# A change to a kernel

A Trainium2 kernel in raw Bass. Each change is traced through the code before it is run; then its result is given, and at the end why.

## The inputs

From the reference program:

~~~python
kernel_name = 'mk_hybrid_d1_jaxref_r4_6d0092'
~~~

The reference program's inputs, by name, type and shape:

~~~text
L0_attn_a_x: float32 [16, 512, 256]
L0_attn_a_Wq: float32 [256, 256]
L0_attn_a_Wk: float32 [256, 256]
L0_attn_a_Wv: float32 [256, 256]
L0_attn_a_Wo: float32 [256, 256]
L0_attn_b_Wq: float32 [8, 256, 32]
L0_attn_b_bq: float32 [8, 32]
L0_attn_b_Wk: float32 [8, 256, 32]
L0_attn_b_bk: float32 [8, 32]
L0_attn_b_Wv: float32 [8, 256, 32]
L0_attn_b_bv: float32 [8, 32]
L0_attn_b_Wc2q: float32 [8, 32, 8]
L0_attn_b_bc2q: float32 [8, 8]
L0_attn_b_Wo: float32 [256, 256]
L0_attn_b_bo: float32 [256]
L0_attn_b_g1: float32 [256]
L0_attn_b_beta1: float32 [256]
L0_attn_b_g2: float32 [256]
L0_attn_b_beta2: float32 [256]
L0_attn_b_W1: float32 [256, 1024]
L0_attn_b_b1: float32 [1024]
L0_attn_b_Wm: float32 [1024, 8]
L0_attn_b_bm: float32 [8]
L0_attn_b_Wqo: float32 [8, 1024]
L0_attn_b_bqo: float32 [1024]
L0_attn_b_W2: float32 [1024, 256]
L0_attn_b_b2: float32 [256]
L0_ffn_w_gate: float32 [704, 256]
L0_ffn_w_up: float32 [704, 256]
L0_ffn_w_down: float32 [256, 704]
~~~

## The kernel

This version passes the check below. Parts that the changes do not touch are left out, as marked.

~~~python
import concourse.bass as bass
from concourse import mybir
from contextlib import ExitStack
FP32 = mybir.dt.float32
FP16 = mybir.dt.float16
FP32R = mybir.dt.float32r
ALU = mybir.AluOpType
ACT = mybir.ActivationFunctionType
AX = mybir.AxisListType
P = 128
SEQS, SEQ, H = 16, 512, 256
TILES = SEQ // P
KC = H // P
LN_EPS = 1e-5
def x_tile(xs, s, t):
    return xs[:, bass.ds(s, 1), t, :].rearrange("p a h -> p (a h)")
def wait(eng, sem, value):
    if not isinstance(value, int) or value > 0:
        eng.wait_ge(sem, value)
A_GROUPS = 16
A_AFTER_SWITCH = 12
A_STRIDE = 22
A_NEAR = 32
A_FAR = 16
A_REST = A_FAR + A_NEAR
# ... lines 26 to 45 left out
def attention_a(nc, s_passed, xs, ident, consts, x_in, w_q, w_k, w_v, w_o, masks):
    front = len(A_SIDE_FRONT)
    ctx = ExitStack()
    with ctx:
        def sb(name, shape, dt=FP32):
            return ctx.enter_context(nc.sbuf_tensor("a_" + name, shape, dt))
        def pb(name, shape):
            return ctx.enter_context(nc.psum_tensor("a_" + name, shape, FP32))
        def sem(name):
            return ctx.enter_context(nc.semaphore("a_" + name))
# ... lines 56 to 61 left out
        mv = sb("mv", [P, TILES, 2])
        vare = sb("vare", [P, TILES])
        rstd = sb("rstd", [P, TILES])
        xh = sb("xh", [P, TILES, H])
# ... lines 66 to 75 left out
        inv_sums = sb("inv_sums", [P, TILES, 8])
        rec = sb("rec", [P, 2, TILES, P])
# ... lines 78 to 87 left out
        s_ln = sem("ln_statistics")
        s_var = sem("variance_ready")
        s_rstd = sem("rstd_ready")
        s_xh = sem("xh_ready")
# ... lines 92 to 103 left out
        s_inv = sem("inverse_sums_ready")
        s_rec = sem("reciprocal_ready")
        s_rsb = sem("rsb_ready")
        s_o = sem("out_moved")
# ... lines 108 to 160 left out
        def _(sp):
# ... lines 162 to 169 left out
            def place(s, job):
# ... lines 171 to 175 left out
                for b, h in enumerate(((0, 0, 1), (0, 1, 0))[i]):
                    for e in range(2):
                        frm = part[64 * e:64 * e + 64, i, h, 0:(A_WIDE if job == "K1" else SEQ)].bitcast(FP32)
                        at = slice(64 * e + 16 * b, 64 * e + 16 * b + 16)
                        to = (wide_k if c else stack_k)[at, :, :] if i else stack_q[at, e, c, :, :]
# ... lines 181 to 184 left out
            def place_rest(s):
# ... lines 186 to 189 left out
                for t in range(TILES - 1):
                    rows = [r for r in range(A_STRIDE - 1, A_FAR * A_STRIDE, A_STRIDE) if r // P == t]
# ... lines 192 to 213 left out
        def _(pool):
# ... lines 215 to 219 left out
            def rstd_of(s):
                pool.wait_ge(s_var, s + 1)
                pool.tensor_tensor(out=rstd[:], in0=vare[:], in1=consts[:, 0:TILES],
                                   op=ALU.pow).then_inc(s_rstd, 1)
# ... lines 224 to 227 left out
        def _(dve):
            def statistics(s):
                wait(dve, s_x, (s + 1) * 16)
                for t in range(TILES):
                    dve.bn_stats(out=stats[:, t, :], in_=x_tile(xs, s, t)).then_inc(s_ln, 1)
                dve.wait_ge(s_ln, s * 9 + 4)
                dve.sem_inc(s_passed, 1)
                for t in range(TILES):
                    dve.bn_aggr(out=mv[:, t, :], in_=stats[:, t, :]).then_inc(s_ln, 1)
                dve.wait_ge(s_ln, s * 9 + 8)
                dve.tensor_scalar(out=vare[:], in0=mv[:, :, 1], scalar1=LN_EPS, scalar2=None,
                                  op0=ALU.add).then_inc(s_var, 1)
            def normalise(s):
                dve.wait_ge(s_rstd, s + 1)
                for t in range(TILES):
                    dve.tensor_scalar(out=xh[:, t, :], in0=x_tile(xs, s, t), scalar1=mv[:, t, 0:1],
                                      scalar2=rstd[:, t:t + 1], op0=ALU.subtract, op1=ALU.mult)\
                       .then_inc(s_xh, 1)
                dve.sem_inc(s_ln, 1)
            def move_side(s, order, job):
# ... lines 248 to 258 left out
                elif job[0] == "V":
                    if s is None and c == 0:
                        dve.wait_ge(s_zero, 1)
                    src = side[:].rearrange("p (a e d) -> p a e d", e=2, d=16)
# ... lines 263 to 274 left out
            def mask_max(s, n, j):
# ... lines 276 to 281 left out
                dve.tensor_tensor_reduce(out=probs[:, n % 2, j, 0:keys(n)], in0=mask_of(n), in1=score[j][:, 0:keys(n)],
                                         scale=-1.0, scalar=3.0e38, op0=ALU.add, op1=ALU.min,
# ... lines 284 to 290 left out
            def reciprocals(s, c):
# ... lines 292 to 294 left out
                src = inv_sums[:].rearrange("p t h -> p (t h)").unsqueeze(2).to_broadcast([P, 8 * TILES, 16])
# ... lines 296 to 331 left out
        def _(act):
# ... lines 333 to 350 left out
            def exps(s, n, j):
# ... lines 352 to 355 left out
                act.activation(probs[:, n % 2, j, 0:keys(n)], probs[:, n % 2, j, 0:keys(n)], ACT.Exp,
                               bias=negmax[:, n, j:j + 1], scale=-1.0,
# ... lines 358 to 380 left out
        def _(pe):
# ... lines 382 to 427 left out
            def turn_head(s, n, j):
                pe.wait_ge(s_prob, s * 64 + 4 * n + j + 1)
                wait(pe, (s_mv_v, s_mv_a)[j % 2], s * 32 + 2 * n + j // 2)
                for u in range(chunks(n)):
                    rows = A_REST if narrow(n) and u else P
# ... lines 433 to 467 left out
B_HEADS, HD, NQ, FF = 8, 32, 8, 1024
# ... lines 469 to 488 left out
def prepare(nc, ident, wguT, wdT, a, w, front):
# ... lines 490 to 493 left out
    with ctx:
        def sb(name, shape, dt=FP32):
            return ctx.enter_context(nc.sbuf_tensor("w_" + name, shape, dt))
        def pb(name, shape):
            return ctx.enter_context(nc.psum_tensor("w_" + name, shape, FP32))
        def sem(name):
            return ctx.enter_context(nc.semaphore("w_" + name))
# ... lines 501 to 525 left out
        bias = pb("bias", [P, 16])
# ... lines 527 to 534 left out
        s_inv = sem("inverse_ready")
# ... lines 536 to 544 left out
        turns = []
# ... lines 546 to 569 left out
        def _(pool):
# ... lines 571 to 575 left out
            def scale(i):
# ... lines 577 to 651 left out
            dve.tensor_tensor(out=w["rows"][:, 4, :], in0=row1[:], in1=w["rows"][:, 4, :], op=ALU.add)
            dve.tensor_tensor(out=w["rows"][:, 5, :], in0=row2[:], in1=w["rows"][:, 5, :], op=ALU.add).then_inc(s_mv, 1)
# ... lines 654 to 726 left out
class XFront:
    LN = 2 * TILES + 2
    def __init__(self, nc, tiles, ctx, tag, s_passed, consts, x_of, loads):
        def sb(name, shape, dt=FP32):
            return tiles.enter_context(nc.sbuf_tensor(f"{tag}_{name}", shape, dt))
        def sem(name):
            return ctx.enter_context(nc.semaphore(f"{tag}_{name}"))
        self.x_of, self.loads, self.consts = x_of, loads, consts
        self.stats = sb("stats", [P, TILES, 6])
        self.mv = sb("mv", [P, TILES, 2])
        self.vare = sb("vare", [P, TILES])
        self.rstd = sb("rstd", [P, TILES])
        self.nmean = sb("nmean", [P, TILES])
        self.shift = sb("shift", [P, TILES])
        self.xh = sb("xh", [P, TILES * H])
# ... lines 742 to 749 left out
        self.s_xh = sem("x_standardised")
        self.s_ln = sem("norm_steps")
        self.s_var = sem("variance_ready")
        self.s_rstd = sem("rstd_ready")
# ... lines 754 to 756 left out
        self.s_xr = sem("x_marked")
# ... lines 758 to 772 left out
    def pool_scale(self, pool, s):
        wait(pool, self.s_xT, 4 * s)
        pool.wait_ge(self.s_xnq, s + 1)
        pool.tensor_tensor(out=blocks(self.xq[:]), in0=blocks(self.x_mark[:]), in1=spread(self.x_nscale[:], XB),
                           op=ALU.mult).then_inc(self.s_xq, 1)
    def vector_norm(self, dve, s):
        if self.loads:
            dve.wait_ge(self.s_x, 16 * s + 16)
        for t in range(TILES):
            dve.bn_stats(out=self.stats[:, t, :], in_=self.x_of(s)[:, t, :]).then_inc(self.s_ln, 1)
        dve.wait_ge(self.s_ln, s * self.LN + TILES)
        dve.sem_inc(self.s_passed, 1)
        for t in range(TILES):
            dve.bn_aggr(out=self.mv[:, t, :], in_=self.stats[:, t, :]).then_inc(self.s_ln, 1)
        dve.wait_ge(self.s_ln, s * self.LN + 2 * TILES)
        wait(dve, self.s_rstd, 2 * s)
        dve.tensor_scalar(out=self.nmean[:], in0=self.mv[:, :, 0], scalar1=-1.0, scalar2=None, op0=ALU.mult)
        dve.tensor_scalar(out=self.vare[:], in0=self.mv[:, :, 1], scalar1=LN_EPS, scalar2=None,
                          op0=ALU.add).then_inc(self.s_var, 1)
    def vector_scales(self, dve, s):
        wait(dve, self.s_xq, s)
        dve.wait_ge(self.s_xh, TILES * s + TILES)
        dve.tensor_reduce(out=self.x_amax[:], in_=blocks(self.xh[:]), axis=AX.X, op=ALU.max,
                          apply_absolute_value=True).then_inc(self.s_ln, 1)
        dve.wait_ge(self.s_ln, s * self.LN + 2 * TILES + 1)
        dve.tensor_scalar(out=self.x_nscale[:], in0=self.x_amax[:], scalar1=-SIXTH, scalar2=-SCALE_MIN,
                          op0=ALU.mult, op1=ALU.min)
        dve.tensor_scalar(out=self.x_amax[:], in0=self.x_amax[:], scalar1=SIXTH * TIE_DOWN, scalar2=SCALE_MIN,
                          op0=ALU.mult, op1=ALU.max).then_inc(self.s_ln, 1)
        dve.wait_ge(self.s_ln, s * self.LN + 2 * TILES + 2)
        dve.reciprocal(out=self.x_inv[:], in_=self.x_amax[:]).then_inc(self.s_xinv, 1)
    def vector_round(self, dve, s):
        dve.wait_ge(self.s_xu, s + 1)
        dve.wait_ge(self.s_xmag, s + 1)
        dve.scalar_tensor_tensor(out=self.x_mark[:], in0=self.x_mag[:], scalar=FLOOR, in1=self.xu[:],
                                 op0=ALU.max, op1=ALU.add).then_inc(self.s_xr, 1)
        dve.wait_ge(self.s_xr, s + 1)
        dve.scalar_tensor_tensor(out=self.x_mark[:], in0=self.x_mag[:], scalar=FLOOR, in1=self.x_mark[:],
                                 op0=ALU.max, op1=ALU.subtract).then_inc(self.s_xnq, 1)
    def scalar_standard(self, act, s):
        act.wait_ge(self.s_rstd, 2 * s + 2)
        wait(act, self.s_xu, s)
        for t in range(TILES):
            act.activation(self.xh[:, t * H:(t + 1) * H], self.x_of(s)[:, t, :], ACT.Identity,
                           bias=self.shift[:, t:t + 1], scale=self.rstd[:, t:t + 1]).then_inc(self.s_xh, 1)
    def scalar_magnitude(self, act, s):
        act.wait_ge(self.s_xu, s + 1)
        act.activation(self.x_mag[:], self.xu[:], ACT.Abs, scale=GROW).then_inc(self.s_xmag, 1)
def ffn(nc, tag, front, ident, wguT, wdT, x_from, x_to, kept):
# ... lines 822 to 825 left out
    with ctx:
        def sb(name, shape, dt=FP32):
            return ctx.enter_context(nc.sbuf_tensor(f"{tag}_{name}", shape, dt))
        def pb(name, shape):
            return ctx.enter_context(nc.psum_tensor(f"{tag}_{name}", shape, FP32))
        def sem(name):
            return ctx.enter_context(nc.semaphore(f"{tag}_{name}"))
# ... lines 833 to 858 left out
        s_inv = sem("inverse_ready")
# ... lines 860 to 870 left out
        def has(q):
            return not isinstance(q, int) or q < SEQS
# ... lines 873 to 891 left out
        def _(sp):
# ... lines 893 to 902 left out
            for dst, src in kept:
                sp.dma_start(dst, src).then_inc(s_out, 16)
# ... lines 905 to 913 left out
            sp.wait_ge(s_out, 16 * (SEQS + len(kept)))
        @block.gpsimd
        def _(pool):
# ... lines 917 to 919 left out
            def divide(s, t):
                T, i = tile(s, t), t % 2
                pool.wait_ge(s_inv, T + 1)
                pool.tensor_tensor(out=blocks(hu[:, i, :]), in0=blocks(hid[:, i, :]), in1=spread(inv[:, i, :], NB),
                                   op=ALU.mult).then_inc(s_hu, 1)
            def scale(s, t):
# ... lines 926 to 929 left out
                pool.tensor_tensor(out=blocks(hq[:, i, 0:INNER]), in0=blocks(h_mark[:, i, :]),
                                   in1=spread(nscale[:, t, :], NB), op=ALU.mult).then_inc(s_hq, 1)
# ... lines 932 to 947 left out
        def _(dve):
            def front_low(s, t):
                dve.wait_ge(s_xhi, 4 * s + t + 1)
                at = slice(t * P, (t + 1) * P)
                dve.tensor_tensor(out=xqT[:, 1, :, at], in0=xT_bank[:, 0:H].rearrange("p (k c) -> p k c", k=KC),
                                  in1=xqT[:, 0, :, at], op=ALU.subtract).then_inc(s_xTm, 1)
            def hidden(s, t):
# ... lines 955 to 960 left out
                dve.tensor_tensor(out=hid[:, i, :].rearrange("p (a b) -> p a b", a=2),
                                  in0=silu[:, i, :].rearrange("p (a b) -> p a b", a=2),
                                  in1=up[:, :, both], op=ALU.mult).then_inc(s_hid, 1)
# ... lines 964 to 967 left out
                dve.tensor_scalar(out=nscale[:, t, :], in0=amax[:, i, :], scalar1=-SIXTH, scalar2=-SCALE_MIN,
                                  op0=ALU.mult, op1=ALU.min)
                dve.tensor_scalar(out=amax[:, i, :], in0=amax[:, i, :], scalar1=SIXTH * TIE_DOWN, scalar2=SCALE_MIN,
                                  op0=ALU.mult, op1=ALU.max).then_inc(s_h, 1)
                dve.wait_ge(s_h, 2 * T + 2)
                dve.reciprocal(out=inv[:, i, :], in_=amax[:, i, :]).then_inc(s_inv, 1)
            def round_hidden(s, t):
# ... lines 975 to 979 left out
                dve.scalar_tensor_tensor(out=h_mark[:, i, :], in0=h_mag[:, i, :], scalar=FLOOR, in1=hu[:, i, :],
                                         op0=ALU.max, op1=ALU.add).then_inc(s_hr, 1)
                dve.wait_ge(s_hr, T + 1)
                dve.scalar_tensor_tensor(out=h_mark[:, i, :], in0=h_mag[:, i, :], scalar=FLOOR, in1=h_mark[:, i, :],
                                         op0=ALU.max, op1=ALU.subtract).then_inc(s_nq, 1)
            def residual(s, t):
                T = tile(s, t)
                dve.wait_ge(s_y, T + 1)
                dve.tensor_tensor(out=front.x_of(s)[:, t, :], in0=y_bank[:, 0:H], in1=front.x_of(s)[:, t, :],
                                  op=ALU.add).then_inc(s_add, 1)
            def body(s):
                for n, t, behind in slots(s):
# ... lines 992 to 995 left out
                    if behind(3):
                        residual(*behind(3))
# ... lines 998 to 1010 left out
        def _(act):
# ... lines 1012 to 1022 left out
            def magnitude(s, t):
# ... lines 1024 to 1027 left out
                act.activation(h_mag[:, t % 2, :], hu[:, t % 2, :], ACT.Abs, scale=GROW).then_inc(s_mag, 1)
# ... lines 1029 to 1104 left out
            front_turn(0, 0)
            front_turn(0, 1)
            run(pe, body)
B_GROUPS = 8
B_SLOTS = 16
# ... lines 1110 to 1115 stand in the diff
    (1, 3, "N0", "S", 1),
    (2, 2, "z0", "S", -1),
    (3, 2, "z1", "S", -1),
    (5, 0, "G0", "S", 1),
    (5, 2, "R0", "S", 0),
    (6, 2, "m0", "S", -1),
# ... lines 1122 to 1133 left out
    (14, 3, "xT0", "T1", 2),
    (15, 1, "xT1", "S", 2),
]
B_OFFSET = {name: off for _, _, name, _, off in B_JOBS}
B_BANK = {name: bank for _, _, name, bank, _ in B_JOBS}
def has(q):
    return not isinstance(q, int) or 0 <= q < SEQS
# ... lines 1141 to 1148 left out
def b_bodies(engine, body, loop_from):
    for s in range(-2, loop_from):
        body(s)
    for s in range(loop_from, SEQS - 2):
        body(s)
    for s in range(SEQS - 2, SEQS + 1):
        body(s)
def attention_b(nc, s_passed, ident, consts, w, u, kept, front, x_from, x_to):
    ctx = ExitStack()
    with ctx:
        def sb(name, shape, dt=FP32):
            return ctx.enter_context(nc.sbuf_tensor("b_" + name, shape, dt))
        def pb(name, shape):
            return ctx.enter_context(nc.psum_tensor("b_" + name, shape, FP32))
        def sem(name):
            return ctx.enter_context(nc.semaphore("b_" + name))
        G1, BETA1, G2, BETA2, ROW1, ROW2 = range(6)
        def row(i):
            return w["rows"][:, i, :].unsqueeze(1).to_broadcast([P, TILES, H])
        xin = sb("xin", [P, TILES, H])
        xres = sb("xres", [P, TILES, H])
        stats = sb("stats", [P, 3, TILES, 6])
# ... lines 1171 to 1178 stand in the diff
        zT = sb("zT", [P, KC, SEQ])
        base = sb("base", [P, SEQ])
        n2 = sb("n2", [P, 64])
        rn = sb("rn", [P, 64])
        rn8 = sb("rn8", [P, TILES * P])
        square = rn8
        hi = sb("hi", [P, SEQ], FP16)
        lo = sb("lo", [P, SEQ], FP16)
        units = sb("units", [96, 2, B_HEADS, SEQ], FP16)
# ... lines 1188 to 1192 left out
        inv_sums = sb("inv_sums", [P, TILES, 4])
        rec = sb("rec", [P, TILES, P])
        pT = sb("pT", [P, 2, 4, TILES, P])
        rsb = rec[:].rearrange("p t c -> p (t c)")
        oT = sb("oT", [P, 2, SEQ])
        x1 = sb("x1", [P, TILES, H])
        x2 = sb("x2", [P, TILES, H])
        qm = sb("qm", [P, TILES, NQ])
        th = sb("th", [P, TILES, NQ])
        turns = sb("turns", [P, TILES, NQ])
        whole = sb("whole", [P, TILES, NQ])
        qe = sb("qe", [P, TILES, NQ])
        qeT = zT[0:NQ, 0, :]
# ... lines 1206 to 1208 left out
        spare = pb("spare", [P, SEQ])
        bank = {"S": spare[:], "T0": turned[0][:].rearrange("p t c -> p (t c)"),
                "T1": turned[1][:].rearrange("p t c -> p (t c)")}
        s_xin = sem("xin_loaded")
        s_xres = sem("xres_loaded")
# ... lines 1214 to 1220 stand in the diff
        s_job = sem("side_ready")
        s_free = {b: sem(f"side_free_{b}") for b in bank}
        s_sq = sem("squares_ready")
        s_rn = sem("inverse_norms_ready")
        s_rn8 = sem("inverse_norms_spread")
# ... lines 1226 to 1236 left out
        s_turn = sem("probs_turned")
        s_mv_v = sem("turned_moved_by_vector")
        s_mv_a = sem("turned_moved_by_scalar")
        s_pv = sem("pv_done")
# ... lines 1241 to 1248 stand in the diff
        s_m = sem("middle_steps")
        s_th = sem("tanh_ready")
# ... lines 1251 to 1257 stand in the diff
            eng.wait_ge(s_job, b_count(s, None, job))
        def freed(eng, s, job):
            eng.wait_ge(s_free[B_BANK[job]], b_count(s, B_BANK[job], job))
        block = ctx.enter_context(nc.Block())
        @block.sync
        def _(sp):
            def one(ap, q):
                return ap.rearrange("s (t p) h -> p (s t) h", p=P)[:, bass.ds(q * TILES, TILES), :]
            def load_next(q):
                wait(sp, s_xh, 4 * q)
                sp.dma_start(xin[:], one(x_from, q)).then_inc(s_xin, 16)
# ... lines 1269 to 1274 left out
            def place_units(q):
# ... lines 1276 to 1278 left out
                for src, blocks_ in ((hi, ((0, 0), (0, 1), (1, 0), (1, 2))), (lo, ((0, 2), (0, 3), (1, 1), (1, 3)))):
                    if src is lo:
                        sp.wait_ge(s_ulo, q + 1)
                    for i, b in blocks_:
                        sp.dma_start(units[NQ * b:NQ * (b + 1), i, :, :], src[64 * i:64 * i + 64, :]).then_inc(s_qs, 16)
            def place(s, c):
                freed(sp, s, f"K{c}")
# ... lines 1286 to 1291 left out
            def body(s):
# ... lines 1293 to 1303 left out
                if s == SEQS - 1:
                    sp.wait_ge(s_turn, 32 * s + 16)
                    sp.sem_inc(s_passed, 1)
                    for dst, src in kept:
                        sp.dma_start(dst, src).then_inc(s_kept, 16)
# ... lines 1309 to 1312 left out
            store_x(SEQS - 1)
            sp.wait_ge(s_kept, 16 * len(kept))
            sp.wait_ge(s_store, 16 * SEQS)
        @block.gpsimd
# ... lines 1317 to 1327 stand in the diff
            def low_part(q):
                pool.wait_ge(s_uhi, q + 1)
                tt(out=lo[:], in0=base[:], in1=hi[:], op=ALU.subtract).then_inc(s_ulo, 1)
            def add_row1(s):
                pool.wait_ge(s_xh, 4 * (s + 1) + 4)
                if has(s):
# ... lines 1334 to 1388 stand in the diff
                for t in range(TILES):
# ... lines 1390 to 1405 stand in the diff
                steady(x1, s, 1)
            def statistics2(s):
# ... lines 1408 to 1430 stand in the diff
                side, done = bank[B_BANK[job]], s_free[B_BANK[job]]
                pair = side.rearrange("p (a h) -> p a h", a=2)
                d = slice(2 * c, 2 * c + 2)
                ready(dve, s, job)
                if job == "z1":
                    dve.tensor_copy(zT[:, 1, :], side).then_inc(done, 1)
                elif job == "B0":
                    wait(dve, s_ulo, q)
                    dve.tensor_scalar(out=base[:], in0=side, scalar1=w["bqk"][:], scalar2=None,
                                      op0=ALU.add).then_inc(done, 1)
                elif job == "N0":
                    dve.tensor_scalar(out=n2[:], in0=side[:, 0:64], scalar1=NORM2_MIN, scalar2=None,
                                      op0=ALU.max).then_inc(done, 1)
                elif job == "G0":
                    dve.tensor_tensor(out=base[:], in0=base[:], in1=side, op=ALU.mult).then_inc(done, 1)
                elif job[0] in "QK":
                    i = "QK".index(job[0])
                    dve.wait_ge(s_hi, 4 * q + 2 * c + i + 1)
                    dve.scalar_tensor_tensor(out=part[:, i, 1, :], in0=side, scalar=w[("bq", "bk")[i]][:, c:c + 1],
                                             in1=part[:, i, 0, :], op0=ALU.add, op1=ALU.subtract).then_inc(done, 1)
                elif job[0] == "y":
                    dve.wait_ge(s_xr, q + 1)
                    wait(dve, s_row2, q)
                    dve.tensor_tensor(out=x1[:, d, :], in0=pair, in1=xr[:, d, :], op=ALU.add).then_inc(done, 1)
                elif job == "m0":
                    dve.tensor_tensor(out=qm[:], in0=side[:, 0:TILES * NQ].rearrange("p (t q) -> p t q", q=NQ),
                                      in1=w["bm"][:].unsqueeze(1).to_broadcast([P, TILES, NQ]),
                                      op=ALU.add).then_inc(done, 1)
                elif job == "t0":
                    dve.tensor_copy(qeT, side[0:NQ, :]).then_inc(done, 1)
                else:
                    dve.wait_ge(s_row2, q + 1)
                    dve.tensor_tensor(out=x2[:, d, :], in0=pair, in1=x2[:, d, :], op=ALU.add).then_inc(done, 1)
            def move_out(s, c):
# ... lines 1465 to 1475 stand in the diff
                dve.scalar_tensor_tensor(out=u[:, g, d, :], in0=u[:, g, d, :], scalar=10.0, in1=score[:, d, :],
                                         op0=ALU.add, op1=ALU.mult).then_inc(s_u, 1)
            def total_max(s, n, j):
                dve.wait_ge(s_score, 32 * s + 4 * n + j + 1)
# ... lines 1480 to 1482 left out
                dve.tensor_tensor_reduce(out=u[:, n, j, :], in0=u[:, n, j, :], in1=score[:, j, :], scale=-0.05, scalar=3.0e38,
                                         op0=ALU.add, op1=ALU.min, accum_out=negmax[:, n, j:j + 1]).then_inc(s_mask, 1)
            def move_turned(s, n, j):
                dve.wait_ge(s_turn, 32 * s + 4 * n + j + 1)
                wait(dve, s_pv, 8 * s + n - 1)
# ... lines 1488 to 1497 stand in the diff
                for n in range(B_SLOTS):
                    for j in range(4):
                        if has(s) and n < B_GROUPS:
                            total_max(s, n, j)
                        if has(s) and 1 <= n <= B_GROUPS and j in (0, 2):
                            move_turned(s, n - 1, j)
                        if has(s + 1) and n >= B_GROUPS and j in (0, 2):
                            cosine_term(s + 1, n - B_GROUPS, j // 2)
# ... lines 1506 to 1523 stand in the diff
                                front.vector_norm(dve, 0)
                        if (n, j) == (0, 0) and s == SEQS:
                            front.vector_scales(dve, 0)
                        if (n, j) == (5, 0) and s == SEQS:
# ... lines 1528 to 1532 left out
        def _(act):
            def move_side(s, job):
                c = int(job[-1])
                q = s + B_OFFSET[job]
                side, done = bank[B_BANK[job]], s_free[B_BANK[job]]
                if job == "B0":
                    freed(act, s, job)
                    act.activation(square[:], base[:], ACT.Square).then_inc(s_sq, 1)
                    return
                if job == "G0":
                    freed(act, s, job)
# ... lines 1544 to 1547 left out
                if job[:2] == "xT":
                    act.activation(xT[:, c, :], side, ACT.Copy).then_inc(done, 1)
                elif job == "z0":
                    act.activation(zT[:, 0, :], side, ACT.Copy).then_inc(done, 1)
                elif job[0] in "QK":
                    i = "QK".index(job[0])
                    wait(act, s_placed, 96 * (2 * q + c))
                    act.activation(part[:, i, 0, :], side, ACT.Identity,
                                   bias=w[("bq", "bk")[i]][:, c:c + 1]).then_inc(s_hi, 1)
                elif job[0] == "V":
                    act.activation(v[:, 2 * c:2 * c + 2, :], side.rearrange("p (a h) -> p a h", a=2),
                                   ACT.Copy).then_inc(done, 1)
                else:
                    wait(act, s_o, s * 2 + c)
                    act.activation(rsb, side, ACT.Copy).then_inc(done, 1)
            def tanh_of(s):
                freed(act, s, "m0")
                act.activation(th[:], qm[:], ACT.Tanh).then_inc(s_th, 1)
# ... lines 1566 to 1585 stand in the diff
                if has(q - 1):
                    act.wait_ge(s_turn, 32 * (q - 1) + 4 * g + 2 * k + 2)
                act.activation(u[:, g, d, :], score[:, d, :], ACT.Sin, scale=PI_IN).then_inc(s_sin, 1)
            def exps(s, n, j):
                c, t = group(n)
                act.wait_ge(s_mask, 32 * s + 4 * n + j + 1)
                if t == 0 and j == 0:
                    wait(act, s_rec, s * 2 + c - 1)
                act.activation(u[:, n, j, :], u[:, n, j, :], ACT.Exp, bias=negmax[:, n, j:j + 1], scale=-1.0,
# ... lines 1595 to 1599 left out
            MOVES = {(1, 1): "B0", (2, 3): "z0", (5, 1): "G0", (5, 3): "R0", (8, 3): "Q0", (9, 3): "R1", (10, 0): "K0", (13, 0): "V0",
                     (13, 2): "V1", (14, 0): "Q1", (14, 2): "K1", (15, 0): "xT0", (15, 2): "xT1"}
            def body(s):
                for n in range(B_SLOTS):
                    for j in range(4):
                        if has(s) and n < B_GROUPS:
                            exps(s, n, j)
                        if has(s + 1) and n >= B_GROUPS and j in (0, 2):
# ... lines 1608 to 1615 stand in the diff
                        if (n, j) == (7, 1) and has(s - 1):
# ... lines 1617 to 1628 stand in the diff
        @block.tensor
        def _(pe):
            mm = nc.tensor.matmul
            def do_side(s, job):
                c = int(job[-1])
# ... lines 1634 to 1637 left out
                if b != "S":
                    turned_before = 16 * (min(s, SEQS - 1) + 1 if isinstance(s, int) else s + 1)
                    wait(pe, (s_mv_v, s_mv_a)[int(b[1])], turned_before)
                if job[:2] == "xT" or job[0] == "z":
                    src = xh if job[0] == "x" else x1
                    if job[0] == "x":
                        pe.wait_ge(s_xh, 4 * q + 4)
                    else:
                        pe.wait_ge(s_x1, 2 * q + 2)
                    for t in range(TILES):
                        m = nc.tensor.transpose(side[:, t * P:(t + 1) * P], src[:, t, c * P:(c + 1) * P], ident[:])
                elif job[0] in "QKB":
                    if job == "B0":
                        freed(pe, s - 1, "xT0")
                        freed(pe, s - 1, "xT1")
                    m_w = {"Q": w["wq"], "K": w["wk"], "B": w["wqk"]}[job[0]]
                    for k2 in range(KC):
# ... lines 1655 to 1659 left out
                elif job[0] == "G":
                    pe.wait_ge(s_rn8, q + 1)
                    for t in range(TILES):
                        m = nc.tensor.transpose(side[:, t * P:(t + 1) * P], rn8[:, t * P:(t + 1) * P], ident[:])
# ... lines 1664 to 1669 left out
                elif job[0] == "R":
                    pe.wait_ge(s_rec, s * 2 + c + 1)
                    for t in range(TILES):
                        m = nc.tensor.transpose(side[:, t * P:(t + 1) * P], rec[:, t, :], ident[:])
                elif job[0] == "y":
                    pe.wait_ge(s_o, s * 2 + 2)
# ... lines 1676 to 1680 left out
                elif job[0] == "m":
                    freed(pe, s, "z1")
                    for t in range(TILES):
                        for k2 in range(KC):
                            m = mm(side[:, NQ * t:NQ * (t + 1)], zT[:, k2, t * P:(t + 1) * P], w["wm"][:, k2, :],
                                   start=k2 == 0, stop=k2 == KC - 1)
                elif job[0] == "t":
                    pe.wait_ge(s_qe, q + 1)
                    for t in range(TILES):
                        m = nc.tensor.transpose(side[0:NQ, t * P:(t + 1) * P], qe[:, t, :], ident[:])
                else:
                    freed(pe, s, "t0")
# ... lines 1693 to 1725 left out
            def weigh(s, n):
# ... lines 1727 to 1729 left out
                if t == 0:
                    wait(pe, s_o, s * 2 + c)
                if n == 0:
                    freed(pe, s - 1, "V0")
                    freed(pe, s - 1, "V1")
                for t2 in range(TILES):
                    for j in range(4):
                        h = HD * (4 * c + j)
                        m = mm(out_acc[32 * j:32 * j + 32, t * P:(t + 1) * P], v[:, t2, h:h + HD],
# ... lines 1739 to 1758 left out
def setup(nc, ident, consts):
    ctx = ExitStack()
    with ctx:
# ... lines 1762 to 1764 left out
        def _(pool):
            pool.memset(ident[:], 0.0).then_inc(s_i, 1)
            pool.memset(consts[:], -0.5).then_inc(s_i, 1)
# ... lines 1768 to 1770 left out
def program(nc, a, out):
    kept_gu = nc.dram_tensor("kept_gu", [P, 2, KC, 2 * INNER], FP32, kind="Internal").ap()
    kept_d = nc.dram_tensor("kept_d", [P, IC, H], FP32, kind="Internal").ap()
    x_before_b = nc.dram_tensor("x_before_b", [SEQS, SEQ, H], FP32, kind="Internal").ap()
    x_after_b = nc.dram_tensor("x_after_b", [SEQS, SEQ, H], FP32, kind="Internal").ap()
    with ExitStack() as whole:
        ident = whole.enter_context(nc.sbuf_tensor("ident", [P, P], FP32))
        consts = whole.enter_context(nc.sbuf_tensor("consts", [P, 8], FP32))
        s_passed = whole.enter_context(nc.semaphore("waits_passed"))
        with nc.sbuf_tensor("b_u", [P, B_GROUPS, 4, SEQ], FP32) as u:
            pass
        with ExitStack() as over_u:
# ... lines 1783 to 1786 left out
            front2 = XFront(nc, over_u, whole, "f2", s_passed, consts, lambda s: later[0][:, s - 1, :, :] if s else x0[:], True)
        xs = whole.enter_context(nc.sbuf_tensor("xs", [P, SEQS, TILES, H], FP32))
        setup(nc, ident, consts)
        attention_a(nc, s_passed, xs, ident, consts, a["x"], a["a_wq"], a["a_wk"], a["a_wv"], a["a_wo"], a["masks"])
        with ExitStack() as half:
            w = b_weights(lambda name, shape: half.enter_context(nc.sbuf_tensor("b_" + name, shape, FP32)))
            with ExitStack() as own:
                wguT = own.enter_context(nc.sbuf_tensor("f1_wguT", [P, 2, KC, 2 * INNER], FP32R))
                wdT = own.enter_context(nc.sbuf_tensor("f1_wdT", [P, IC, H], FP32))
                front = XFront(nc, own, own, "f1", s_passed, consts, lambda s: xs[:, s, :, :], False)
# ... lines 1797 to 1803 left out
def layouts(np, inputs):
# ... lines 1805 to 1843 left out
    rows = np.stack([b["g1"], b["beta1"], b["g2"], b["beta2"], b["bo"], b["b2"]])
# ... lines 1845 to 1877 left out
~~~

## The check

Each version is built for the chip and then run in the instruction-level simulator with its race detector on. The run must end, and the outputs must be finite and agree with the reference within bounds. A version can fail by a data race, a semaphore race, a deadlock, NaN or inf, wrong values, a read of memory that it has not written, or a refusal by the build. The simulator fills memory that was never written with NaN and refuses most reads of bytes that still belong to an earlier tile.

## Change 1, to the kernel above

~~~diff
--- before.py
+++ after.py
@@ -1110,6 +1110,7 @@
 PI_IN = 3.1415895
 TWO_PI_IN = 6.283185
 NORM2_MIN = 1e-30
+B_LN_STEPS = 20
 ROUND = 1.5 * 2.0 ** 23
 B_JOBS = [
     (0, 3, "B0", "S", 1),
@@ -1171,8 +1172,8 @@
         mv = sb("mv", [P, 3, TILES, 2])
         vare = sb("vare", [P, 3, TILES])
         rstd = sb("rstd", [P, 3, TILES])
-        nmean = sb("nmean", [P, 3, TILES])
-        shift = sb("shift", [P, 3, TILES])
+        nmean = sb("nmean", [P, TILES])
+        squares = sb("squares", [P, TILES, H])
         xh = sb("xh", [P, TILES, H])
         xr = sb("xr", [P, TILES, H])
         xT = sb("xT", [P, KC, SEQ])
@@ -1214,7 +1215,6 @@
         s_store = sem("x_stored")
         s_kept = sem("kept_weights_back")
         s_ln = [sem(f"norm_steps{k}") for k in range(3)]
-        s_var = [sem(f"variance_ready{k}") for k in range(3)]
         s_rstd = [sem(f"rstd_ready{k}") for k in range(3)]
         s_xh = sem("xh_ready")
         s_xr = sem("residual_input_ready")
@@ -1241,8 +1241,6 @@
         s_inv = sem("inverse_sums_ready")
         s_rec = sem("reciprocal_ready")
         s_o = sem("out_moved")
-        s_nrm1 = sem("normalised1_ready")
-        s_nrm2 = sem("normalised2_ready")
         s_x1 = sem("x1_ready")
         s_x2 = sem("x2_ready")
         s_row2 = sem("row2_added")
@@ -1251,7 +1249,6 @@
         s_cos = sem("cosine_ready")
         s_qe = sem("middle_ready")
         s_add = sem("residual_added")
-        s_standard = (s_xh, s_nrm1, s_nrm2)
         def group(n):
             return n // TILES, n % TILES
         def ready(eng, s, job):
@@ -1317,11 +1314,59 @@
         def _(pool):
             tt = pool.tensor_tensor
             def rstd_of(q, k):
-                pool.wait_ge(s_var[k], q + 1)
-                wait(pool, s_standard[k], TILES * q)
+                pool.wait_ge(s_ln[k], 2 * TILES * (q + 1))
+                pool.tensor_scalar(out=vare[:, k, :], in0=mv[:, k, :, 1], scalar1=LN_EPS, scalar2=None,
+                                   op0=ALU.add).then_inc(s_rstd[k], 1)
+                pool.wait_ge(s_rstd[k], 2 * q + 1)
                 tt(out=rstd[:, k, :], in0=vare[:, k, :], in1=consts[:, 0:TILES], op=ALU.pow).then_inc(s_rstd[k], 1)
-                pool.wait_ge(s_rstd[k], 2 * q + 1)
-                tt(out=shift[:, k, :], in0=nmean[:, k, :], in1=rstd[:, k, :], op=ALU.mult).then_inc(s_rstd[k], 1)
+            def summed(src, out, done):
+                width = H // 2
+                while width:
+                    to = out.unsqueeze(2) if width == 1 else squares[:, :, 0:width]
+                    tt(out=to, in0=src[:, :, 0:width], in1=src[:, :, width:2 * width], op=ALU.add).then_inc(s_ln[0], 1)
+                    done += 1
+                    pool.wait_ge(s_ln[0], done)
+                    src, width = squares, width // 2
+                return done
+            def centre(q):
+                pool.wait_ge(s_xin, 16 * q + 16)
+                done = summed(xin, nmean[:], B_LN_STEPS * q)
+                pool.tensor_scalar(out=nmean[:], in0=nmean[:], scalar1=-1.0 / H, scalar2=None,
+                                   op0=ALU.mult).then_inc(s_ln[0], 1)
+                pool.wait_ge(s_ln[0], done + 1)
+                for t in range(TILES):
+                    m = pool.tensor_scalar(out=xin[:, t, :], in0=xin[:, t, :], scalar1=nmean[:, t:t + 1], scalar2=None,
+                                           op0=ALU.add)
+                m.then_inc(s_ln[0], 1)
+            def variance(q):
+                done = B_LN_STEPS * q + 10
+                pool.wait_ge(s_ln[0], done)
+                tt(out=squares[:], in0=xin[:], in1=xin[:], op=ALU.mult).then_inc(s_ln[0], 1)
+                pool.wait_ge(s_ln[0], done + 1)
+                done = summed(squares, vare[:, 0, :], done + 1)
+                pool.tensor_scalar(out=vare[:, 0, :], in0=vare[:, 0, :], scalar1=1.0 / H, scalar2=LN_EPS, op0=ALU.mult,
+                                   op1=ALU.add).then_inc(s_ln[0], 1)
+                pool.wait_ge(s_ln[0], done + 1)
+                tt(out=rstd[:, 0, :], in0=vare[:, 0, :], in1=consts[:, 0:TILES], op=ALU.pow).then_inc(s_rstd[0], 1)
+            def normalise(q):
+                pool.wait_ge(s_rstd[0], q + 1)
+                if q > 0:
+                    freed(pool, q - 3, "xT0")
+                    freed(pool, q - 3, "xT1")
+                for t in range(TILES):
+                    pool.tensor_scalar(out=xh[:, t, :], in0=xin[:, t, :], scalar1=rstd[:, 0, t:t + 1], scalar2=None,
+                                       op0=ALU.mult).then_inc(s_xh, 1)
+            def applied(x, q, k, gain, shift, done):
+                pool.wait_ge(s_rstd[k], 2 * q + 2)
+                for t in range(TILES):
+                    m = pool.scalar_tensor_tensor(out=x[:, t, :], in0=x[:, t, :], scalar=mv[:, k, t, 0:1],
+                                                  in1=w["rows"][:, gain, :], op0=ALU.subtract, op1=ALU.mult)
+                m.then_inc(done, 1)
+                pool.wait_ge(done, 2 * q + 1)
+                for t in range(TILES):
+                    m = pool.scalar_tensor_tensor(out=x[:, t, :], in0=x[:, t, :], scalar=rstd[:, k, t:t + 1],
+                                                  in1=w["rows"][:, shift, :], op0=ALU.mult, op1=ALU.add)
+                m.then_inc(done, 1)
             def inverse_norms(s):
                 freed(pool, s, "N0")
                 tt(out=rn[:], in0=n2[:], in1=consts[:, 0:1].to_broadcast([P, 64]), op=ALU.pow).then_inc(s_rn, 1)
@@ -1334,55 +1379,82 @@
                     freed(pool, s, "y0")
                     freed(pool, s, "y1")
                 tt(out=xr[:], in0=xh[:], in1=row(ROW1), op=ALU.add).then_inc(s_xr, 1)
-            def affine1(q):
-                pool.wait_ge(s_nrm1, 4 * q + 4)
-                tt(out=x1[:], in0=x1[:], in1=row(G1), op=ALU.mult).then_inc(s_x1, 1)
-                pool.wait_ge(s_x1, 2 * q + 1)
-                tt(out=x1[:], in0=x1[:], in1=row(BETA1), op=ALU.add).then_inc(s_x1, 1)
             def add_row2(q):
                 pool.wait_ge(s_x1, 2 * q + 2)
                 wait(pool, s_add, q)
                 tt(out=x2[:], in0=x1[:], in1=row(ROW2), op=ALU.add).then_inc(s_row2, 1)
-            def affine2(q):
-                pool.wait_ge(s_nrm2, 4 * q + 4)
-                tt(out=x2[:], in0=x2[:], in1=row(G2), op=ALU.mult).then_inc(s_x2, 1)
-                pool.wait_ge(s_x2, 2 * q + 1)
-                tt(out=x2[:], in0=x2[:], in1=row(BETA2), op=ALU.add).then_inc(s_x2, 1)
+            def spread_norms(q):
+                pool.wait_ge(s_rn, q + 1)
+                pool.tensor_copy(rn8[:].rearrange("p (b q h) -> p b q h", q=NQ, h=B_HEADS),
+                                 rn[:].rearrange("p (b h) -> p b h", h=B_HEADS).unsqueeze(2)
+                                 .to_broadcast([P, 2 * TILES, NQ, B_HEADS])).then_inc(s_rn8, 1)
+            def spread_sums(s, c):
+                wait(pool, s_o, 2 * s + c)
+                pool.wait_ge(s_inv, 2 * s + c + 1)
+                src = inv_sums[:].rearrange("p t h -> p (t h)").unsqueeze(2).to_broadcast([P, 4 * TILES, HD])
+                pool.tensor_copy(rec[:].rearrange("p t (h d) -> p (t h) d", d=HD), src).then_inc(s_rec, 1)
+            def middle(s):
+                q = s - 1
+                freed(pool, s, "m0")
+                pool.tensor_scalar(out=turns[:], in0=qm[:], scalar1=0.125, scalar2=0.25,
+                                   op0=ALU.mult, op1=ALU.add).then_inc(s_m, 1)
+                pool.wait_ge(s_m, 4 * q + 1)
+                pool.tensor_scalar(out=whole[:], in0=turns[:], scalar1=ROUND, scalar2=ROUND,
+                                   op0=ALU.add, op1=ALU.subtract).then_inc(s_m, 1)
+                pool.wait_ge(s_m, 4 * q + 2)
+                tt(out=turns[:], in0=turns[:], in1=whole[:], op=ALU.subtract).then_inc(s_m, 1)
+                pool.wait_ge(s_m, 4 * q + 3)
+                pool.tensor_scalar(out=turns[:], in0=turns[:], scalar1=0.5, scalar2=-0.5, op0=ALU.min,
+                                   op1=ALU.max).then_inc(s_m, 1)
+            def middle_product(q):
+                pool.wait_ge(s_th, q + 1)
+                pool.wait_ge(s_cos, q + 1)
+                tt(out=qe[:], in0=th[:], in1=turns[:], op=ALU.mult).then_inc(s_qe, 1)
             def residual(q):
                 pool.wait_ge(s_x2, 2 * q + 2)
                 pool.wait_ge(s_xres, 16 * q + 16)
                 tt(out=xres[:], in0=x2[:], in1=xres[:], op=ALU.add).then_inc(s_add, 1)
             def body(s):
-                if has(s - 2):
-                    affine2(s - 2)
-                    residual(s - 2)
                 if has(s + 1):
                     inverse_norms(s)
+                    spread_norms(s + 1)
+                if has(s):
+                    spread_sums(s, 0)
+                if has(s + 1):
+                    low_part(s + 1)
                 if has(s - 1):
                     add_row2(s - 1)
-                if has(s + 1):
-                    low_part(s + 1)
                 if has(s + 2):
-                    rstd_of(s + 2, 0)
+                    centre(s + 2)
+                if has(s - 1):
+                    middle(s)
+                if has(s):
+                    spread_sums(s, 1)
+                if has(s - 1):
+                    middle_product(s - 1)
+                if s == SEQS:
+                    front.pool_scale(pool, 0)
+                if has(s + 2):
+                    variance(s + 2)
                 if has(s + 1):
                     add_row1(s)
+                if has(s + 2):
+                    normalise(s + 2)
                 if has(s):
                     rstd_of(s, 1)
                 if s == SEQS - 1:
                     front.pool_norm(pool, 0)
-                if s == SEQS:
-                    front.pool_scale(pool, 0)
+                if has(s):
+                    applied(x1, s, 1, G1, BETA1, s_x1)
                 if has(s - 1):
                     rstd_of(s - 1, 2)
-                if has(s):
-                    affine1(s)
+                    applied(x2, s - 1, 2, G2, BETA2, s_x2)
+                    residual(s - 1)
                 if s == SEQS - 1:
                     front.pool_divide(pool, 0)
             for i in range(2):
                 pool.memset(units[:, i, :, :], 0.0)
             b_bodies(pool, body, 2)
-            affine2(SEQS - 1)
-            residual(SEQS - 1)
         @block.vector
         def _(dve):
             def steady(src, q, k):
@@ -1390,16 +1462,9 @@
                     dve.bn_stats(out=stats[:, k, t, :], in_=src[:, t, :]).then_inc(s_ln[k], 1)
                 dve.wait_ge(s_ln[k], 8 * q + TILES)
                 dve.sem_inc(s_passed, 1)
+                wait(dve, (s_x1, s_x2)[k - 1], 2 * q)
                 for t in range(TILES):
                     dve.bn_aggr(out=mv[:, k, t, :], in_=stats[:, k, t, :]).then_inc(s_ln[k], 1)
-                dve.wait_ge(s_ln[k], 8 * q + 2 * TILES)
-                wait(dve, s_rstd[k], 2 * q)
-                dve.tensor_scalar(out=nmean[:, k, :], in0=mv[:, k, :, 0], scalar1=-1.0, scalar2=None, op0=ALU.mult)
-                dve.tensor_scalar(out=vare[:, k, :], in0=mv[:, k, :, 1], scalar1=LN_EPS, scalar2=None,
-                                  op0=ALU.add).then_inc(s_var[k], 1)
-            def statistics(q):
-                dve.wait_ge(s_xin, 16 * q + 16)
-                steady(xin, q, 0)
             def statistics1(s):
                 freed(dve, s, "y0")
                 freed(dve, s, "y1")
@@ -1408,23 +1473,6 @@
                 freed(dve, s, "f0")
                 freed(dve, s, "f1")
                 steady(x2, s - 1, 2)
-            def middle(s):
-                q = s - 1
-                freed(dve, s, "m0")
-                dve.tensor_scalar(out=turns[:], in0=qm[:], scalar1=0.125, scalar2=0.25,
-                                  op0=ALU.mult, op1=ALU.add).then_inc(s_m, 1)
-                dve.wait_ge(s_m, 4 * q + 1)
-                dve.tensor_scalar(out=whole[:], in0=turns[:], scalar1=ROUND, scalar2=ROUND,
-                                  op0=ALU.add, op1=ALU.subtract).then_inc(s_m, 1)
-                dve.wait_ge(s_m, 4 * q + 2)
-                dve.tensor_tensor(out=turns[:], in0=turns[:], in1=whole[:], op=ALU.subtract).then_inc(s_m, 1)
-                dve.wait_ge(s_m, 4 * q + 3)
-                dve.tensor_scalar(out=turns[:], in0=turns[:], scalar1=0.5, scalar2=-0.5, op0=ALU.min,
-                                  op1=ALU.max).then_inc(s_m, 1)
-            def middle_product(q):
-                dve.wait_ge(s_th, q + 1)
-                dve.wait_ge(s_cos, q + 1)
-                dve.tensor_tensor(out=qe[:], in0=th[:], in1=turns[:], op=ALU.mult).then_inc(s_qe, 1)
             def move_side(s, job):
                 c = int(job[-1])
                 q = s + B_OFFSET[job]
@@ -1465,11 +1513,6 @@
                 freed(dve, s, f"R{c}")
                 dve.wait_ge(s_pv, s * 8 + 4 * c + 4)
                 dve.tensor_tensor(out=oT[:, c, :], in0=out_acc[:], in1=rsb, op=ALU.mult).then_inc(s_o, 1)
-            def spread_norms(q):
-                dve.wait_ge(s_rn, q + 1)
-                dve.tensor_copy(rn8[:].rearrange("p (b q h) -> p b q h", q=NQ, h=B_HEADS),
-                                rn[:].rearrange("p (b h) -> p b h", h=B_HEADS).unsqueeze(2)
-                                .to_broadcast([P, 2 * TILES, NQ, B_HEADS])).then_inc(s_rn8, 1)
             def cosine_term(q, g, k):
                 d = slice(2 * k, 2 * k + 2)
                 dve.wait_ge(s_sin, 16 * q + 2 * g + k + 1)
@@ -1488,10 +1531,8 @@
                 dve.tensor_copy(pT[:, n % 2, j, :, :], turned[0][:]).then_inc(s_mv_v, 1)
             def reciprocals(s, c):
                 dve.wait_ge(s_prob, 32 * s + 16 * c + 16)
+                wait(dve, s_rec, 2 * s + c)
                 dve.reciprocal(out=inv_sums[:], in_=sums[:, c, :, :]).then_inc(s_inv, 1)
-                dve.wait_ge(s_inv, 2 * s + c + 1)
-                src = inv_sums[:].rearrange("p t h -> p (t h)").unsqueeze(2).to_broadcast([P, 4 * TILES, HD])
-                dve.tensor_copy(rec[:].rearrange("p t (h d) -> p (t h) d", d=HD), src).then_inc(s_rec, 1)
             MOVES = {(1, 0): "B0", (2, 0): "N0", (3, 3): "z1", (5, 1): "G0", (6, 3): "m0", (8, 3): "Q0", (10, 1): "K0", (10, 3): "t0",
                      (11, 1): "y0", (11, 3): "y1", (12, 1): "f0", (12, 3): "f1", (14, 1): "Q1", (14, 3): "K1"}
             def body(s):
@@ -1506,18 +1547,10 @@
                         job = MOVES.get((n, j))
                         if job and has(s + B_OFFSET[job]):
                             move_side(s, job)
-                        if (n, j) == (4, 2) and has(s + 1):
-                            spread_norms(s + 1)
                         if (n, j) in ((4, 1), (8, 1)) and has(s):
                             reciprocals(s, n // 8)
                         if (n, j) in ((6, 0), (9, 3)) and has(s):
                             move_out(s, n // 8)
-                        if (n, j) == (7, 1) and has(s - 1):
-                            middle(s)
-                        if (n, j) == (9, 1) and has(s + 2):
-                            statistics(s + 2)
-                        if (n, j) == (9, 0) and has(s - 1):
-                            middle_product(s - 1)
                         if (n, j) == (12, 0) and has(s):
                             statistics1(s)
                             if s == SEQS - 1:
@@ -1566,20 +1599,6 @@
             def cosine_of(q):
                 act.wait_ge(s_m, 4 * q + 4)
                 act.activation(turns[:], turns[:], ACT.Sin, scale=TWO_PI_IN).then_inc(s_cos, 1)
-            def standard(out, src, k, done):
-                for t in range(TILES):
-                    act.activation(out[:, t, :], src[:, t, :], ACT.Identity, bias=shift[:, k, t:t + 1],
-                                   scale=rstd[:, k, t:t + 1]).then_inc(done, 1)
-            def normalise(q):
-                act.wait_ge(s_rstd[0], 2 * q + 2)
-                wait(act, s_xr, q)
-                standard(xh, xin, 0, s_xh)
-            def normalise1(q):
-                act.wait_ge(s_rstd[1], 2 * q + 2)
-                standard(x1, x1, 1, s_nrm1)
-            def normalise2(q):
-                act.wait_ge(s_rstd[2], 2 * q + 2)
-                standard(x2, x2, 2, s_nrm2)
             def sines(q, g, k):
                 d = slice(2 * k, 2 * k + 2)
                 act.wait_ge(s_dots, 32 * q + 4 * g + 2 * k + 2)
@@ -1608,8 +1627,6 @@
                             sines(s + 1, n - B_GROUPS, j // 2)
                         if has(s) and 1 <= n <= B_GROUPS and j in (0, 2):
                             move_turned(s, n - 1, j + 1)
-                        if (n, j) == (15, 3) and has(s - 1):
-                            normalise2(s - 1)
                         job = MOVES.get((n, j))
                         if job and has(s + B_OFFSET[job]):
                             move_side(s, job)
@@ -1617,12 +1634,8 @@
                             tanh_of(s)
                         if (n, j) == (8, 0) and has(s - 1):
                             cosine_of(s - 1)
-                        if (n, j) == (13, 1) and has(s + 2):
-                            normalise(s + 2)
-                        if (n, j) == (14, 1) and has(s):
-                            normalise1(s)
-                            if s == SEQS - 1:
-                                front.scalar_standard(act, 0)
+                        if (n, j) == (14, 1) and s == SEQS - 1:
+                            front.scalar_standard(act, 0)
                         if (n, j) == (3, 0) and s == SEQS:
                             front.scalar_magnitude(act, 0)
             b_bodies(act, body, 1)
~~~

### Trace

1. Hunks in order.
- `B_LN_STEPS = 20` is added.
- `nmean` shrinks to [P, TILES], `shift` goes, and `squares` [P, TILES, H] is added (4 KiB per partition).
- Semaphores `s_var`, `s_nrm1`, `s_nrm2` and the tuple `s_standard` go.
- Pool: `rstd_of` is rewritten. `summed`, `centre`, `variance`, `normalise` and `applied` are new. `affine1` and `affine2` go. `spread_norms`, `spread_sums`, `middle` and `middle_product` arrive from Vector. `body` is reordered, and `residual` moves one body earlier.
- Vector: `steady` loses its scaling tail and gains a wait on `s_x1`/`s_x2`. `statistics` goes, and `reciprocals` waits on `s_rec`.
- Scalar: `standard` and the three normalisations go.

2. Count on `s_ln[0]`. `summed` runs width 128, 64, 32, 16, 8, 4, 2, 1, which is 8 increments. `centre` makes 8, then 9 (scale), then 10 (last subtraction). `variance` waits `B_LN_STEPS * q + 10`, squares (11), sums (19), scales (20). So q=0 ends at 20, q=1 starts at 20, and q=15 ends at 320. Only Pool increments it now, because `steady` is called with k=1 and 2 alone. Closed.

3. Arithmetic of the new norm. The sum is multiplied by -1/H and added to `xin`. The squares are summed, times 1/H plus eps, then `pow` with -0.5. For k=1,2: `(x - mean) * gain`, then `* rstd + shift`. This equals the old standardise and affine. `mv[:, k, t, 0:1]` and `rstd[:, k, t:t + 1]` are [P,1]; `w["rows"][:, gain, :]` is [P,H], matching `x[:, t, :]`. The last sum writes `out.unsqueeze(2)`, [P,4,1], matching `squares[:, :, 0:1]`. In-place halves overlap exactly or not at all.

4. Read-after-write on Pool. The Trainium skill's GPSIMD page warns that consecutive Pool instructions are no barrier between cores. Each sum step has `pool.wait_ge(s_ln[0], done)`. The groups of four in `centre` and `applied` increment only on the last instruction; each core does its share in order, and completion joins all cores, so the last implies the first three. `applied` waits `done, 2 * q + 1` between its loops. `rstd_of` waits `2 * q + 1` between the add and the `pow`, and `applied` waits `2 * q + 2`. `s_rstd[0]` gets one per q, and `normalise` waits `q + 1`. Closed.

5. Is `mv` overwritten while Pool reads it? `wait(dve, (s_x1, s_x2)[k - 1], 2 * q)` comes before `bn_aggr`, and `applied(q-1)` brings that count to 2q. `s_ln[k]` gets 8 per q, and `rstd_of` waits `2 * TILES * (q + 1)`, so statistics have finished reading x1 before `applied` writes it. Closed.

6. `xh`: the old writer was Scalar, which also moved xT. The new writer waits `freed(pool, q - 3, "xT0")` and `"xT1"`. With offset 2, iteration q-3 handles sequence q-1, so those transposes are done. q=0 has no predecessor. The other reader is `add_row1(s)`, directly ahead of `normalise(s + 2)` on Pool, with no wait on `s_xr`. Can the write pass the read? Both use the same partitions, and each Q7 core serves its own 16 partitions and starts N+1 after its share of N. The read of a partition therefore precedes its write. The cross-core hazard in that warning cannot arise here, where both ops are lane-wise and use the same partitions. Whether the detector agrees rests on treating queue order as enough for write-after-read. Vector does the like in `vector_scales` (`x_nscale` reads `x_amax`, then `x_amax` is overwritten). A small risk remains.

7. `xin`: Pool changes it in place. `load_next(q)` waits `s_xh, 4 * q`, met only after `normalise(q-1)`, the last user. `rstd[:, 0]` is rewritten only after `s_xin`, hence after the same count. `squares` and `vare[:, 0]` are rewritten after waits on their last readers.

8. `rn8`, aliased to `square`. Pool writes it after `s_rn`, which follows N0 being freed, hence after the squares were consumed. PE reads it after `s_rn8`. Vector no longer waits on `s_rn` before the next `n2` write; G0, moved by Vector at (5,1), needs `s_rn8`, which is after Pool's read of `n2`. Closed.

9. `rec`/`rsb` and `inv_sums`. `spread_sums(s,c)` waits `s_o, 2 * s + c`: all earlier `move_out` reads of `rsb` are done. `reciprocals` waits `s_rec, 2 * s + c` before overwriting `inv_sums`. For s=0, c=1: `s_rec` ≥ 1, given by `spread_sums(0,0)`. `exps` waiting on `s_rec` still implies the reciprocal read `sums`. Closed.

10. `turns`, `qm`, `th`. `middle` waits freed m0, and its four steps count 4q+1 to 4q+4; Scalar's cosine waits 4q+4. Next-round overwrites follow `s_qe`, then PE t0, then Vector's t0 move at (10,3), before the next m0. Closed.

11. Deadlock, body s in the middle. Pool in turn needs N0 (2,0), reciprocals (4,1), and `s_uhi` after G0 (5,1), which depends on `rn8` already issued. `add_row2(s-1)` needs `s_x1` from the former body. `centre(s+2)` needs the load. `middle` needs m0 (6,3). `spread_sums(s,1)` needs reciprocals (8,1) and move_out (6,0), whose R0 needs `spread_sums(s,0)`, issued earlier. `middle_product` needs tanh (7,1) and cosine (8,0), before t0. `add_row1` needs y0, y1 (11), which need `s_row2` and move_out (9,3), both supplied. `rstd_of(s,1)` needs (12,0). No cycle appears.

12. Could the load for `centre(s+2)` lie too late on sync? The order in `body` there is left out. The old consumer stood on Vector at (9,1), ahead of K0 (10,1), so the load cannot have stood behind K placement; unit placement needs `low_part`, which Pool issues before `centre`. The position of the `xres` load for `residual(s-1)` is also left out; `store_x(SEQS - 1)` after the bodies fits a load inside body s.

13. Ends. Body -2 does centre, variance, normalise for 0. Body -1: `add_row1(-1)` waits `s_xh` 4, which is met. Body 16 does `add_row2(15)`, `middle`, `front.pool_scale` (Vector's round is scheduled from (5,0)), then `applied(x2, 15)` and `residual(15)`; the removed tail is covered. `pool_divide` in body 15 waits on Vector at (0,0) of body 16, and no Pool work stands behind it that Vector needs first.

14. `s_passed` loses one Vector increment per q. Vector and sync both increment it with no mutual order, and no printed line waits on it. No failure is shown.

15. Legality. All new Pool operands are in SBUF (`qm`, `xin`, `inv_sums`, `rn`), none in PSUM. `scalar_tensor_tensor` on Pool is new; the Trainium skill does not say it is refused. Space grows 4 KiB less about 80 bytes; the total cannot be formed.

16. Weighing: no certain fault was found. The riskiest access is Pool's write of `xh` in `normalise`, closed against PE by `freed(pool, q - 3, "xT0")`/`"xT1"` and against `add_row1` by per-core order. Residual doubts are space and the unseen sync order. The forecast is a pass.

Verdict before the run: it passes the check (chance of passing: 77 in 100).

### Result

The version was refused by the build.

~~~text
ValueError: I-28855: Engine Pool is invalid for TensorScalarPtr instruction. Must be DVE. A scalar_tensor_tensor runs only on the Vector engine (DVE), and the compiler refuses the program. Use nc.vector.scalar_tensor_tensor
  line 1457, in _: b_bodies(pool, body, 2)
  line 1152, in b_bodies: body(s)
  line 1448, in body: applied(x1, s, 1, G1, BETA1, s_x1)
  line 1362, in applied: m = pool.scalar_tensor_tensor(out=x[:, t, :], in0=x[:, t, :], scalar=mv[:, k, t, 0:1],
~~~

## Trying a fix

The message refuses `pool.scalar_tensor_tensor` in `applied`, reached from `applied(x1, s, 1, G1, BETA1, s_x1)`: this form exists only on Vector. The change set it off by replacing `affine1` and `affine2` with `applied`, whose two loops both use the form. The three-operand work has to become `tensor_scalar` and `tensor_tensor`. `centre` and `normalise` already built Pool `tensor_scalar` calls with a [P, 1] scalar before this line. Standardising takes both scalars in one `tensor_scalar`; gain and shift take one `tt` each. That makes three dependent steps, so one more count is needed. `s_x1` and `s_x2` must keep two increments per sequence, since their readers wait for `2 * q + 2`. The extra increment therefore goes on `s_rstd[k]`, making three per sequence; its printed waits for k of 1 and 2 stand only in `rstd_of` and `applied`.

~~~diff
--- before.py
+++ after.py
@@ -1318,5 +1318,5 @@
                 pool.tensor_scalar(out=vare[:, k, :], in0=mv[:, k, :, 1], scalar1=LN_EPS, scalar2=None,
                                    op0=ALU.add).then_inc(s_rstd[k], 1)
-                pool.wait_ge(s_rstd[k], 2 * q + 1)
+                pool.wait_ge(s_rstd[k], 3 * q + 1)
                 tt(out=rstd[:, k, :], in0=vare[:, k, :], in1=consts[:, 0:TILES], op=ALU.pow).then_inc(s_rstd[k], 1)
             def summed(src, out, done):
@@ -1358,14 +1358,13 @@
                                        op0=ALU.mult).then_inc(s_xh, 1)
             def applied(x, q, k, gain, shift, done):
-                pool.wait_ge(s_rstd[k], 2 * q + 2)
+                pool.wait_ge(s_rstd[k], 3 * q + 2)
                 for t in range(TILES):
-                    m = pool.scalar_tensor_tensor(out=x[:, t, :], in0=x[:, t, :], scalar=mv[:, k, t, 0:1],
-                                                  in1=w["rows"][:, gain, :], op0=ALU.subtract, op1=ALU.mult)
-                m.then_inc(done, 1)
+                    m = pool.tensor_scalar(out=x[:, t, :], in0=x[:, t, :], scalar1=mv[:, k, t, 0:1],
+                                           scalar2=rstd[:, k, t:t + 1], op0=ALU.subtract, op1=ALU.mult)
+                m.then_inc(s_rstd[k], 1)
+                pool.wait_ge(s_rstd[k], 3 * q + 3)
+                tt(out=x[:], in0=x[:], in1=row(gain), op=ALU.mult).then_inc(done, 1)
                 pool.wait_ge(done, 2 * q + 1)
-                for t in range(TILES):
-                    m = pool.scalar_tensor_tensor(out=x[:, t, :], in0=x[:, t, :], scalar=rstd[:, k, t:t + 1],
-                                                  in1=w["rows"][:, shift, :], op0=ALU.mult, op1=ALU.add)
-                m.then_inc(done, 1)
+                tt(out=x[:], in0=x[:], in1=row(shift), op=ALU.add).then_inc(done, 1)
             def inverse_norms(s):
                 freed(pool, s, "N0")
~~~

No `scalar_tensor_tensor` remains on Pool, and each `tt` has the shape that the old affine steps used. Per sequence `s_rstd[k]` reaches 3q+1, 3q+2 and 3q+3, with a wait after each, while `done` still ends at 2q+2. No space is added by the patch. What remains is the change's own untested part: the left-out sync order and the detector's view of the removed waits. A pass is likelier than not. Chance of passing: 77 in 100.

The patched version failed with a data race.

~~~text
RaceCondition: Single-core race (core 0)
WRITE(b_xh) without proper synchronization with prior op READ(b_xh) which is Pool instruction #289, but this WRITE is only synchronized with Pool instructions through #288.
Prior Instruction I-28775 :  PL TensorTensor wait:S[b_xh_ready]>=4 out=[dt.float32@b_xr_set:[[1024, 128], [1, 1024]]] in=[dt.float32@b_xh_set:[[1024, 128], [1, 1024]], dt.float32@b_rows_set+1024:[[1536, 128], [0, 4], [1, 256]]] op=AluOpType.add  update:S[b_residual_input_ready]++1
[cut]
~~~

### A second try, on top of the first

The refusal of `scalar_tensor_tensor` is gone; a race that it hid now shows. Instruction #289 of Pool is the `tt` in `add_row1`, reading `xh` into `xr`. `normalise`, directly behind it in `body`, writes `xh`, and its waits cover Pool only through #288. The message is cut before it names the write, but `normalise` is now the only printed writer of `b_xh`. The change dropped Scalar's `wait(act, s_xr, q)`, trusting queue order. Before `normalise(q)`, `add_row1(q - 2)` brings `s_xr` to q, so `wait_ge(s_xr, q)` supplies the order. Other printed Pool overwrites were searched: `squares`, `vare`, `rstd`, `nmean`, `turns`, `whole`, `rn`, `x1` and `x2` each follow a wait that covers their last Pool reader, directly or through another engine.

~~~diff
--- before.py
+++ after.py
@@ -1352,4 +1352,5 @@
                 pool.wait_ge(s_rstd[0], q + 1)
                 if q > 0:
+                    pool.wait_ge(s_xr, q)
                     freed(pool, q - 3, "xT0")
                     freed(pool, q - 3, "xT1")
~~~

The wait for `s_xr` at q covers the increment of #289 and its like in every later body. It cannot block for good, since `add_row1(q - 2)` is issued earlier on the same queue and `normalise(0)` skips the wait. No count or space changes. The build now passes, so `squares` fits. Remaining risks are the left-out sync order for `xres` and an indirect ordering chain that the detector does not follow; a pass is likelier. Chance of passing: 80 in 100.

The patched version passed the check.

The run confirms both repairs for the check; the patched version was not run on a chip. Replacing the refused operation cures the fault and keeps the change's work on Pool, with one more step and one more wait per normalisation. The wait on `s_xr` restores the order the race detector asked for and gives up the overlap of `add_row1` with the `xh` writes. The printed code shows no other place to mend.

## Why change 1 failed

Two rules decide the case. First, which engine may run an operation is a rule of its own, beside shapes and memories. Here it comes from the build's message: `scalar_tensor_tensor` belongs to Vector. Before the change, Scalar's `standard` and Pool's `tensor_tensor` in `affine1` and `affine2` did this work, so no Pool line used that operation.

Second, the detector does not take Pool's queue order for order between two Pool instructions: an overwrite like that of `xh`, by an instruction that does not read what it overwrites, needs a wait or an explicit drain that covers the earlier read. Before the change, Scalar wrote `xh` behind `wait(act, s_xr, q)`, and that wait was lost when the write moved. By the Trainium skill's GPSIMD page each core does its share of one instruction before the next, and here both instructions cover the same partitions, so the wait answers the detector's rule rather than the hazard across cores that the page describes.

On a chip. The build refuses this version, so no program exists and nothing reaches a chip.

The trace in hindsight. Step 15 went wrong: "`scalar_tensor_tensor` on Pool is new; the Trainium skill does not say it is refused." It named the right instruction, then let it pass for want of a rule against it: shapes and memory were checked, the engine was not. Every other printed `scalar_tensor_tensor` is issued by `dve`, as in `vector_round`, `round_hidden` and `move_side`. That pattern is no proof, but it marked the operation as unproven on Pool, and step 16 left it out of the residual doubts.

Step 6 found the pair that raced, `add_row1(s)` and `normalise(s + 2)`, and said what the answer rests on. It then took `vector_scales` as a precedent, but the run shows that the detector does not take queue order as enough for this pair. Step 16 called the pair closed by per-core order and dropped the risk that step 6 had kept. The dropped `wait(act, s_xr, q)` was the thing to carry over. With q = s + 2 it demands exactly the increment of that `add_row1`, because body -1 gives the first. The recount of step 2 holds: 10 after `centre`, 20 after `variance`, 320 after q=15.

To carry over. When work moves to Pool, check each operation for support on that engine as well as its operands' memory, and carry over the waits of the old engine: for the race detector an overwrite on Pool, by an instruction that does not read what it overwrites, needs a wait or an explicit drain that covers Pool's earlier read. Here `scalar_tensor_tensor` is refused on Pool, while `tensor_scalar` with two [P,1] scalars and `tensor_tensor` build there.
